# A change to a kernel

A Trainium2 kernel in raw Bass. Each change is traced through the code before it is run; then its result is given, and at the end why.

## The inputs

The reference program's inputs, by name, type and shape:

~~~text
L0_attn_x: float32 [8, 1024, 256]
L0_attn_Wq: float32 [256, 256]
L0_attn_Wk: float32 [256, 256]
L0_attn_Wv: float32 [256, 256]
L0_attn_Wo: float32 [256, 256]
L0_attn_Wa: float32 [256, 16]
L0_attn_ba: float32 [16]
L0_attn_Wb: float32 [256, 16]
L0_attn_bb: float32 [16]
L0_attn_Wgd: float32 [256, 128]
L0_attn_Wgu: float32 [128, 256]
L0_attn_rms_w: float32 [16, 16]
L0_attn_qcw: float32 [256, 4]
L0_attn_qcb: float32 [256]
L0_attn_kcw: float32 [256, 4]
L0_attn_kcb: float32 [256]
L0_attn_vcw: float32 [256, 4]
L0_attn_vcb: float32 [256]
L0_ffn_gate_w: float32 [256, 8]
L0_ffn_w1: float32 [8, 256, 512]
L0_ffn_b1: float32 [8, 512]
L0_ffn_ln1_g: float32 [8, 512]
L0_ffn_ln1_b: float32 [8, 512]
L0_ffn_w2: float32 [8, 512, 256]
L0_ffn_b2: float32 [8, 256]
L0_ffn_ln_g: float32 [256]
L0_ffn_ln_b: float32 [256]
~~~

## The kernel

This version passes the check below. Parts that the changes do not touch are left out, as marked.

~~~python
from contextlib import ExitStack
import concourse.bass as bass
from concourse import mybir
F32 = mybir.dt.float32
F16 = mybir.dt.float16
I32 = mybir.dt.int32
ALU = mybir.AluOpType
ACT = mybir.ActivationFunctionType
AX = mybir.AxisListType.X
P = 128
B, T, D = 8, 1024, 256
H, DH = 16, 16
E, HID = 8, 512
TB = 128
NB = T // TB
KC = D // P
MC = HID // P
TAPS = 4
HALO = TAPS - 1
GRP = 3 * KC
HB = B // 2
HT = HB * TB
NG = NB * B
NTOK = NG * P
ROWS = 512
TILES = 2 * NTOK // ROWS + E - 1
SLOTS = TILES * ROWS
XW = D + 1
BIG = 32768.0
RING = 4
UNITS = 2 * GRP + 2 + 2 + 4
STORED = UNITS - 2
GT = 8
NGT = TB // GT
STEP = 9
LN_EPS = 1e-5
RMS_EPS = 1e-6
NORM_MIN = 1e-12
HEAD_STEPS = 3 * 2 + 2 + 3 * 3 + 6
OUT_STEPS = 3
GROUP_STEPS = GT * STEP + OUT_STEPS
BLOCK_STEPS = 4 + 3 * 3
MAGIC = float(0x5F3759DF)
def bass_delta_moe(nc, x, wqkv, cw, wab, wgd, wgu, wo, gate, w1, w2, b2, rows, cols, out):
    ctx = ExitStack()
    with ctx:
        def sb(name, shape, dt=F32):
            return ctx.enter_context(nc.sbuf_tensor(name, shape, dt))
        def ps(name, shape, dt=F32):
            return ctx.enter_context(nc.psum_tensor(name, shape, dt))
        def sem(name):
            return ctx.enter_context(nc.semaphore(name))
        def dram(name, shape, dt=F32):
            return nc.dram_tensor(name, shape, dt, kind="Internal").ap()
# ... lines 55 to 60 left out
        xs_dram = dram("xs_scratch", (SLOTS, XW))
        ys_dram = dram("ys_scratch", (SLOTS, D))
        z_dram = dram("z_scratch", (NG, P, D))
        ecol_dram = dram("ecol_scratch", (E, P, 2 * MC))
# ... lines 65 to 75 left out
        CONSTS = (1.5, -1.0)
# ... lines 77 to 80 left out
        WPW = KC * TAPS * 3 * D
# ... lines 82 to 94 left out
        NCOL = cols.shape[1]
# ... lines 96 to 99 left out
        ECOL = 3 * MC
# ... lines 101 to 104 left out
        w_mean = sb("w_mean", [P, E * KC])
        x_in = sb("x_in", [P, RING, D])
        xn_row = sb("xn_row", [P, RING, D])
        xhl = sb("xhl", [P, RING, 2 * D], F16)
        junk = sb("junk", [P, 2, HID])
        stat = sb("stat", [P, RING, 6])
        rowpair = sb("rowpair", [P, RING, 2, XW])
        xT_flat = sb("xT", [P, 2 * 2 * KC * B * (HALO + TB)], F16)
        xT = xT_flat[:, :].rearrange("p (a h k b t) -> p a h k b t", a=2, h=2, k=KC, b=B)
# ... lines 114 to 133 left out
        posf = sb("posf", [P, 2, NG])
        posi = sb("posi", [P, 2, NG], I32)
        wsel = sb("wsel", [P, 2, NG])
        kq = sb("kq", [P, 2, 2, DH, TB])
# ... lines 138 to 151 left out
        cmp_flat = head_tmp[:, :, :].rearrange("p a b -> p (a b)").bitcast(F16)
        HG = NG // 2
        cmp_gt = cmp_flat[:, 0:HG * E * E].rearrange("p (b e f) -> p b e f", b=HG, e=E)
        cmp_eq = cmp_flat[:, HG * E * E:2 * HG * E * E].rearrange("p (b e f) -> p b e f", b=HG, e=E)
        ks = sb("ks", [P, DH])
        qs = sb("qs", [P, GT, DH])
        upd = sb("upd", [P, GT, DH])
        o_t1 = sb("o_t1", [P, GT, DH])
        o_t2 = sb("o_t2", [P, GT, DH])
        o_ms = sb("o_ms", [P, TB])
        o_r = sb("o_r", [P, TB])
        o_n = sb("o_n", [P, TB])
        W1W = 2 * 2 * KC * HID
        w1_sb = wp_flat[:, 0:W1W].rearrange("p (s h k c) -> p s h k c", s=2, h=2, k=KC)
        w2_sb = wp_flat[:, W1W:W1W + 2 * 2 * MC * D].bitcast(F32).rearrange("p (s m d) -> p s m d", s=2, m=MC)
        XTW = 2 * 2 * KC * ROWS
        xt_e = xT_flat[:, 0:XTW].rearrange("p (s k h r) -> p s k h r", s=2, k=KC, h=2)
        x_e = xT_flat[:, XTW:XTW + 2 * 2 * MC * XW].bitcast(F32).rearrange("p (s c w) -> p s c w", s=2, c=MC)
        x_e16 = xT_flat[:, XTW:XTW + 2 * 2 * MC * XW].rearrange("p (s c w) -> p s c w", s=2, c=MC)
        ecol_sb = sb("ecol_sb", [P, 2, 2, MC])
        brow1 = sb("brow1", [2, 2, HID], F16)
        brow2 = sb("brow2", [2, 2, D], F16)
        w_slot = sb("w_slot", [P, 2, MC])
        ssq = sb("ssq", [P, 8])
        svar = sb("svar", [P, 8])
        srstd = sb("srstd", [P, 8])
        t_sb = sb("t_sb", [P, 2, HID])
        act_sb = sb("act_sb", [P, 2, MC, 2 * P])
        y_sb = sb("y_sb", [P, 2, 2, D])
        fstat = sb("fstat", [P, RING, 6])
        s_sb = sb("s_sb", [P, 2, D])
        oT_v = wp_flat[:, 0:2 * KC * B * TB].bitcast(F32).rearrange("p (g b t) -> p g b t", g=KC, b=B)
        x_ps = ps("x_ps", [P, 2, 2, HT], F16)
        h_ps = ps("h_ps", [P, 2, HT])
        t_ps = ps("t_ps", [P, MC, 2 * P])
        y_ps = ps("y_ps", [P, 2, D])
        l_ps = ps("l_ps", [P, HT])
        def unit_ps(i):
            return h_ps[:, i, :] if i < 2 else t_ps[:, 2 * (i - 2):2 * (i - 1), :].rearrange("p a b -> p (a b)")
        xtr_ps = x_ps[:, :, 0, :].rearrange("p r (h k t) -> p r h k t", h=2, k=KC)
        so_ps = (y_ps[:, 0, :], l_ps[:, 0:D])
        names = """w_in w1_raw0 w1_raw1 w1_free w1_split w1_out const_ready wsplit setup_done
        b1_ps b1_ready b1_out b1_in brow_split brow_out zero_out dsetup
        x_in0 x_in1 x_in2 x_in3 xn_out0 xn_out1 xn_out2 xn_out3 xh_out0 xh_out1 xh_out2 xh_out3
        xsum xneg xctr xsq xstat xpow xn_ready xhi_ready xlo_ready halo_done tr_full tr_free lg_full lg_free
        u_full u_free gd_ready stage_out0 stage_out1 stage_out2 stage_out3
        heads_in head_step step block_step o_ready o_out
        gmax gexp dgate sel_ready pre_full ddisp pos_ready et_ready
        pair_in0 pair_in1 pair_in2 pair_in3 pair_w scat0 scat1 scat2 scat3
        xe_in0 xe_in1 w1_e0 w1_e1 w2_e0 w2_e1 x_tr x_ev wt_done h_full sq_done var_done r_done t_done t_tr g_done y_full y_ev y_out0 y_out1
        fx_in0 fx_in1 fx_in2 fx_in3 ga0 ga1 ga2 ga3 f_add f_acc fsum fneg fctr fsum2 fvar frstd z_norm fmul z_ready z_silu
        z_out0 z_out1 z_out2 z_out3
        og_in oT_in og_done s_full s_free ax_in0 ax_in1 ax_in2 ax_in3 a_mul res_done out0 out1 out2 out3""".split()
        s = {n: sem(n) for n in names}
        def ring(name, n=RING):
            return [s[f"{name}{i}"] for i in range(n)]
        x_in_s, xn_out_s, xh_out_s, stage_out_s = ring("x_in"), ring("xn_out"), ring("xh_out"), ring("stage_out")
        pair_in_s, scat_s, fx_in_s, ga_s = ring("pair_in"), ring("scat"), ring("fx_in"), ring("ga")
        z_out_s, ax_in_s, out_s = ring("z_out"), ring("ax_in"), ring("out")
        w1_raw_s, xe_in_s, w1_e_s, w2_e_s, y_out_s = ring("w1_raw", 2), ring("xe_in", 2), ring("w1_e", 2), ring("w2_e", 2), ring("y_out", 2)
        N_CONST = 13 + len(CONSTS)
        N_IN = 9
        N_STORE = NB * STORED
        def stage_index(tau, w):
            return tau * STORED + (w if w < 2 * GRP else w - 2)
        kq_flat = kq[:, :, :, :, :].rearrange("p a b d t -> p (a b d t)")
        taps_b = kq_flat[:, 0:TAPS * 3 * D].rearrange("p (k c) -> p k c", k=TAPS)
        wqkv_raw = kq_flat[:, TAPS * 3 * D:(TAPS + KC) * 3 * D].rearrange("p (k c) -> p k c", k=KC)
        pair_flat = rowpair[:, :, :, :].rearrange("p r a w -> p (r a w)")
        wtap = pair_flat[:, 0:3 * D]
        wgd_raw = pair_flat[:, 3 * D:3 * D + KC * P].rearrange("p (k c) -> p k c", k=KC)
        wab_raw = pair_flat[:, 3 * D + KC * P:3 * D + KC * P + KC * 2 * H].rearrange("p (k c) -> p k c", k=KC)
        brow32 = pair_flat[0:E, 1100:1100 + HID + D]
        y_flat = y_sb[:, :, :, :].rearrange("p a c d -> p (a c d)")
        brow16 = t_sb[:, :, :].rearrange("p a b -> p (a b)").bitcast(F16)[0:E, 0:2 * (HID + D)].rearrange("p (h c) -> p h c", h=2)
        w1_raw = y_flat.rearrange("p (s h) -> p s h", s=2)
        w1_ctr = s_sb[:, :, :].rearrange("p s d -> p (s d)")
        w1_parts = head_tmp[:, :, :].rearrange("p a b -> p (a b)").bitcast(F16)[:, 0:2 * KC * HID].rearrange(
            "p (h k c) -> p h k c", h=2, k=KC)
        zeros = act_sb[:, :, :, :].rearrange("p a m t -> p (a m t)")[:, 0:MC * XW].rearrange("p (c w) -> p c w", c=MC)
        block = ctx.enter_context(nc.Block())
        def tile_of(dram_, n):
            tau, b = n // B, n % B
            return dram_[b, tau * TB:(tau + 1) * TB, :]
        @block.sync
        def _(sp):
            sp.dma_start(cols_sb[:, :], cols).then_inc(s["w_in"], 16)
            sp.dma_start(rows_sb[:, :, :], rows.rearrange("(o r) d -> o r d", o=1).broadcast_to([P, 2, D])).then_inc(s["w_in"], 16)
            sp.dma_start(taps_b, cw.rearrange("(o k) c -> o k c", o=1).broadcast_to([P, TAPS, 3 * D])).then_inc(s["w_in"], 16)
            sp.dma_start(wqkv_raw, wqkv.rearrange("(k p) c -> p k c", p=P)).then_inc(s["w_in"], 16)
            sp.dma_start(wgd_raw, wgd.rearrange("(k p) c -> p k c", p=P)).then_inc(s["w_in"], 16)
            sp.dma_start(wab_raw, wab.rearrange("(k p) c -> p k c", p=P)).then_inc(s["w_in"], 16)
            sp.dma_start(wgu_sb[:, :], wgu).then_inc(s["w_in"], 16)
            sp.dma_start(wo_sb[:, :, :], wo.rearrange("(k p) c -> p k c", p=P)).then_inc(s["w_in"], 16)
            sp.dma_start(gate_sb[:, :, :], gate.rearrange("(k p) c -> p k c", p=P)).then_inc(s["w_in"], 16)
            for n in range(RING):
                sp.dma_start(x_in[:, n, :], tile_of(x, n)).then_inc(x_in_s[n], 16)
            sp.wait_ge(s["b1_ready"], 1)
            sp.dma_start(b1_dram.rearrange("e (m p) -> p (e m)", p=P), b1_ctr[:, :, :].rearrange("p e m -> p (e m)"),
                         allow_slow_non_contiguous=True).then_inc(s["b1_out"], 16)
            sp.dma_start(ecol_dram.rearrange("e p c -> p e c"),
# ... lines 253 to 264 left out
            def row_step(n):
                sl = n % RING
                sp.wait_ge(s["xn_ready"], n + 1)
                if n + RING < NG:
                    sp.dma_start(x_in[:, sl, :], tile_of(x, n + RING)).then_inc(x_in_s[sl], 16)
                sp.dma_start(xn_dram[n], xn_row[:, sl, :]).then_inc(xn_out_s[sl], 16)
                sp.wait_ge(s["xlo_ready"], n + 1)
                sp.dma_start(xh_dram[n], xhl[:, sl, :].bitcast(F32)).then_inc(xh_out_s[sl], 16)
            def unit_store(tau, w):
# ... lines 274 to 283 left out
                elif w < 2 * GRP + 4:
                    half = w - 2 * GRP - 2
                    for which in range(2):
                        dst = ab_dram[tau, which, half * HB:(half + 1) * HB, :, :]
                        sp.dma_start(dst.rearrange("b h t -> h b t"),
                                     src[which * H:(which + 1) * H, :].rearrange("p (b t) -> p b t", b=HB)).then_inc(done, 8 * 2)
                else:
                    half, g = (w - 2 * GRP - 4) // 2, w % 2
                    sp.dma_start(gate_dram[tau, g, :, half * HT:(half + 1) * HT], src).then_inc(done, 16)
            def stage_total(slot, upto):
                n = 0
                for i in range(slot, upto, RING):
                    w = i % STORED
                    n += 32 if 2 * GRP <= w < 2 * GRP + 2 else 16
                return n
            def load_heads(tau):
                par = tau % 2
                for sl in range(RING):
                    sp.wait_ge(stage_out_s[sl], stage_total(sl, (tau + 1) * STORED))
                if tau >= 2:
                    sp.wait_ge(s["o_out"], (tau - 1) * 16)
                for src, dst in ((1, kq[:, par, 0, :, :]), (0, kq[:, par, 1, :, :]), (2, bv[:, par, :, :])):
                    sp.dma_start(dst.rearrange("p d t -> p (d t)"),
                                 qkv_dram[tau, src].rearrange("b (h d) t -> (b h) (d t)", h=H)).then_inc(s["heads_in"], 16)
                for which, dst in ((0, decay[:, par, :]), (1, beta[:, par, :])):
                    sp.dma_start(dst, ab_dram[tau, which].rearrange("b h t -> (b h) t")).then_inc(s["heads_in"], 16)
            def store_o(tau):
                sp.wait_ge(s["o_ready"], tau + 1)
                sp.dma_start(o_dram[tau].rearrange("b (h j) t -> (b h) (j t)", h=H),
                             kq[:, tau % 2, 1, :, :].rearrange("p j t -> p (j t)")).then_inc(s["o_out"], 16)
# ... lines 314 to 317 left out
            for tau in range(NB):
                for w in range(UNITS):
                    unit_store(tau, w)
                    if tau + 1 < NB and 2 <= w < 2 + B:
                        row_step((tau + 1) * B + w - 2)
                    if tau == 0 and w == 4:
                        sp.wait_ge(s["brow_split"], 2)
                        sp.dma_start(brow_dram, brow16).then_inc(s["brow_out"], 16)
# ... lines 326 to 337 left out
            def pair_load(g):
                sl = g % RING
                if g >= RING:
                    sp.wait_ge(scat_s[sl], g // RING * 32)
                for a in range(2):
                    sp.dma_start(rowpair[:, sl, a, 0:D], xh_dram[g]).then_inc(pair_in_s[sl], 16)
            for g in range(RING):
                pair_load(g)
# ... lines 346 to 355 left out
            def load_rows(k):
                sl = k % 2
                if k >= 2:
                    sp.wait_ge(s["x_tr"], 2 * (k - 1))
                    sp.wait_ge(s["wt_done"], k - 1)
                sp.dma_start(x_e[:, sl, :, :], xs_dram.rearrange("(k c p) w -> k p c w", c=MC, p=P)[k]).then_inc(xe_in_s[sl], 16)
            def load_w1(k):
# ... lines 363 to 366 left out
                sp.dma_start(w1_sb[:, sl, :, :, :].rearrange("p h k c -> p (h k c)"),
                             w1_dram[bass.ds(e, 1)].rearrange("o p c -> (o p) c")).then_inc(w1_e_s[sl], 16)
                sp.dma_start(brow1[:, sl, :], brow_dram[bass.ds(e, 1), :, 0:HID].rearrange("o h c -> (o h) c")).then_inc(w1_e_s[sl], 16)
                if k >= 2:
                    sp.wait_ge(s["y_full"], 4 * (k - 1))
                sp.dma_start(ecol_sb[:, sl, :, :].rearrange("p n m -> p (n m)"),
                             ecol_dram[bass.ds(e, 1)].rearrange("o p c -> (o p) c")).then_inc(w2_e_s[sl], 16)
                sp.dma_start(w2_sb[:, sl, :, :],
                             w2[bass.ds(e, 1)].rearrange("o (m p) d -> p (o m) d", p=P)).then_inc(w2_e_s[sl], 16)
                sp.dma_start(brow2[:, sl, :], brow_dram[bass.ds(e, 1), :, HID:HID + D].rearrange("o h c -> (o h) c")).then_inc(w2_e_s[sl], 16)
            ys_view = ys_dram.rearrange("(u c p) d -> u p c d", c=2, p=P)
            def store_y(u):
                sp.wait_ge(s["y_ev"], 2 * u + 2)
                sp.dma_start(ys_view[u], y_sb[:, u % 2, :, :]).then_inc(y_out_s[u % 2], 16)
# ... lines 381 to 395 left out
            def xn_load(g):
                sl = g % RING
                if g >= RING:
                    sp.wait_ge(s["z_silu"], g - RING + 1)
                sp.dma_start(x_in[:, sl, :], xn_dram[g]).then_inc(fx_in_s[sl], 16)
            for g in range(RING):
                xn_load(g)
            for g in range(NG):
                sp.wait_ge(s["z_silu"], g + 1)
                sp.dma_start(z_dram[g], xhl[:, g % RING, :].bitcast(F32)).then_inc(z_out_s[g % RING], 16)
                if g + RING < NG:
# ... lines 407 to 409 left out
            def res_load(g):
                sl = g % RING
                if g >= RING:
                    sp.wait_ge(s["res_done"], g - RING + 1)
                sp.dma_start(x_in[:, sl, :], tile_of(x, g)).then_inc(ax_in_s[sl], 16)
                sp.dma_start(xn_row[:, sl, :], z_dram[g]).then_inc(ax_in_s[sl], 16)
            for g in range(RING):
                res_load(g)
            for tau in range(NB):
# ... lines 419 to 430 left out
                for b in range(B):
                    n = tau * B + b
                    sp.wait_ge(s["res_done"], n + 1)
                    sp.dma_start(tile_of(out, n), rowpair[:, n % RING, 0, 0:D]).then_inc(out_s[n % RING], 16)
                    if n + RING < NG:
                        res_load(n + RING)
# ... lines 437 to 439 left out
        def _(pe):
            def split3(out_, w_hi, w_lo, x_hi, x_lo, n, of):
                parts = ((w_hi, x_hi), (w_hi, x_lo), (w_lo, x_hi))
                for i, (a_, b_) in enumerate(parts):
                    last = nc.tensor.matmul(out_, a_, b_, start=(n == 0 and i == 0), stop=(n == of - 1 and i == 2))
                return last
            pe.wait_ge(s["const_ready"], N_CONST)
# ... lines 447 to 451 left out
            def transposes(n):
                sl = n % RING
                pe.wait_ge(s["xlo_ready"], n + 1)
                if n >= 2:
                    pe.wait_ge(s["tr_free"], n - 1)
                for h in range(2):
                    for k in range(KC):
                        last = nc.tensor.transpose(xtr_ps[:, n % 2, h, k, :], xhl[:, sl, h * D + k * P:h * D + (k + 1) * P], ident16[:, :])
                last.then_inc(s["tr_full"], 1)
            def xpart(tau, h, k, half):
                return xT[:, tau % 2, h, k, half * HB:(half + 1) * HB, HALO:]
            def unit(tau, w):
# ... lines 464 to 480 left out
                elif w < 2 * GRP + 4:
                    half = w - 2 * GRP - 2
                    for k in range(KC):
                        last = split3(o_[0:2 * H, :].rearrange("p (b t) -> p b t", b=HB), wab_hi[:, k, :], wab_lo[:, k, :],
                                      xpart(tau, 0, k, half), xpart(tau, 1, k, half), k, KC)
                else:
                    half, g = (w - 2 * GRP - 4) // 2, w % 2
                    pe.wait_ge(s["gd_ready"], tau * 2 + half + 1)
# ... lines 489 to 492 left out
            for tau in range(NB):
# ... lines 494 to 496 left out
                for b in range(B):
                    for k in range(KC):
                        xh, xl = xT[:, tau % 2, 0, k, b, HALO:], xT[:, tau % 2, 1, k, b, HALO:]
                        for i, (a_, b_) in enumerate(((xh, gate_hi), (xh, gate_lo), (xl, gate_hi), (xl, gate_lo))):
                            last = nc.tensor.matmul(l_ps[:, b * E:(b + 1) * E], a_, b_[:, k, :],
                                                    start=k == 0 and i == 0, stop=k == KC - 1 and i == 3)
                last.then_inc(s["lg_full"], 1)
                for w in range(UNITS):
                    unit(tau, w)
                    if tau + 1 < NB and 2 <= w < 2 + B:
                        transposes((tau + 1) * B + w - 2)
            pe.wait_ge(s["sel_ready"], 1)
# ... lines 509 to 513 left out
            def rows_in(k):
                sl = k % 2
                pe.wait_ge(xe_in_s[sl], 16 * (k // 2 + 1))
                for j in range(KC):
                    if k >= 1:
                        pe.wait_ge(s["x_ev"], 2 * (k - 1) + j + 1)
                    else:
                        pe.wait_ge(s["tr_free"], NG)
                    for h in range(2):
# ... lines 523 to 526 left out
            def hidden(u):
# ... lines 528 to 532 left out
                for c in range(2):
# ... lines 534 to 536 left out
                    for j in range(KC):
                        for i, (h, wh) in enumerate(((0, 0), (0, 1), (1, 0))):
                            nc.tensor.matmul(h_ps[:, c, :], xt_e[:, sl, j, h, r], w1_sb[:, sl, wh, j, :],
                                             start=j == 0 and i == 0, stop=False)
                    nc.tensor.matmul(h_ps[:, c, :], ones16[:, :], brow1[:, sl, :], start=False, stop=True).then_inc(s["h_full"], 1)
            def turn(u):
                if u >= 1:
                    pe.wait_ge(s["g_done"], MC * u)
                for c in range(2):
                    pe.wait_ge(s["t_done"], 2 * u + c + 1)
                    for m in range(MC):
                        last = nc.tensor.transpose(t_ps[:, m, c * P:(c + 1) * P], t_sb[:, c, m * P:(m + 1) * P], ident[:, :])
                        if c == 1:
                            last.then_inc(s["t_tr"], 1)
                        elif m == MC - 1:
                            last.then_inc(s["t_tr"], 1)
# ... lines 553 to 568 left out
            for u in range(2 * TILES):
# ... lines 570 to 572 left out
                expert_out(u)
                if u % 2 == 0 and u // 2 + 1 < TILES:
                    rows_in(u // 2 + 1)
            pe.wait_ge(s["y_ev"], 4 * TILES)
# ... lines 577 to 586 left out
        def _(act):
            A = nc.scalar.activation
            act.wait_ge(s["setup_done"], 1)
            act.wait_ge(s["b1_ready"], 1)
            def stats(n):
                sl = n % RING
                act.wait_ge(x_in_s[sl], (n // RING + 1) * 16)
                if n >= RING:
                    act.wait_ge(s["xn_ready"], n - RING + 1)
                A(junk[:, 0, 0:D], x_in[:, sl, :], ACT.Identity, accum_out=stat[:, sl, 0:1]).then_inc(s["xsum"], 1)
                act.wait_ge(s["xsum"], n + 1)
                A(stat[:, sl, 1:2], stat[:, sl, 0:1], ACT.Copy, scale=-1.0 / D).then_inc(s["xneg"], 1)
                act.wait_ge(s["xneg"], n + 1)
                A(x_in[:, sl, :], x_in[:, sl, :], ACT.Identity, bias=stat[:, sl, 1:2]).then_inc(s["xctr"], 1)
                act.wait_ge(s["xctr"], n + 1)
                A(junk[:, 0, 0:D], x_in[:, sl, :], ACT.Square, accum_out=stat[:, sl, 2:3]).then_inc(s["xsq"], 1)
                act.wait_ge(s["xsq"], n + 1)
                A(stat[:, sl, 3:4], stat[:, sl, 2:3], ACT.Copy, scale=1.0 / D, bias=LN_EPS).then_inc(s["xstat"], 1)
            def norm(n):
                sl = n % RING
                act.wait_ge(s["xpow"], n + 1)
                if n >= RING:
                    act.wait_ge(xn_out_s[sl], n // RING * 16)
                    act.wait_ge(xh_out_s[sl], n // RING * 16)
                    act.wait_ge(s["tr_full"], n - RING + 1)
                A(xn_row[:, sl, :], x_in[:, sl, :], ACT.Copy, scale=stat[:, sl, 4:5]).then_inc(s["xn_ready"], 1)
                act.wait_ge(s["xn_ready"], n + 1)
                A(xhl[:, sl, 0:D], xn_row[:, sl, :], ACT.Copy).then_inc(s["xhi_ready"], 1)
            def columns(n):
                tau, b = n // B, n % B
                act.wait_ge(s["tr_full"], n + 1)
                if tau >= 2 and b == 0:
                    act.wait_ge(s["u_full"], (tau - 1) * UNITS - 4)
                    act.wait_ge(s["halo_done"], tau)
                A(xT[:, tau % 2, :, :, b, HALO:].rearrange("p h k t -> p (h k) t"),
                  xtr_ps[:, n % 2, :, :, :].rearrange("p h k t -> p (h k) t"), ACT.Copy).then_inc(s["tr_free"], 1)
            def unit(tau, w):
# ... lines 624 to 640 left out
                elif w < 2 * GRP + 4:
                    A(stage[0:2 * H, st % RING, :], o_[0:2 * H, :], ACT.Sigmoid, bias=ab_b).then_inc(s["u_free"], 1)
                else:
                    A(stage[:, st % RING, :], o_, ACT.Sigmoid).then_inc(s["u_free"], 1)
            def stage_total(slot, upto):
                n = 0
                for i in range(slot, upto, RING):
                    w = i % STORED
                    n += 32 if 2 * GRP <= w < 2 * GRP + 2 else 16
                return n
            for n in range(B + 3):
# ... lines 652 to 674 left out
            def rows_ev(k):
                sl = k % 2
                act.wait_ge(xe_in_s[sl], 16 * (k // 2 + 1))
                if k >= 2:
                    act.wait_ge(s["y_ev"], 4 * (k - 1))
                A(w_slot[:, sl, :], x_e[:, sl, :, D:D + 1].rearrange("p c w -> p (c w)"), ACT.Copy).then_inc(s["wt_done"], 1)
                for j in range(KC):
                    act.wait_ge(s["x_tr"], 2 * k + j + 1)
                    if k >= 2:
                        act.wait_ge(s["h_full"], 4 * (k - 1))
                    A(xt_e[:, sl, j, :, :].rearrange("p h r -> p (h r)"), x_ps[:, j, :, :].rearrange("p h r -> p (h r)"),
                      ACT.Copy).then_inc(s["x_ev"], 1)
            def squares(u):
                for c in range(2):
                    q = 2 * u + c
                    act.wait_ge(s["h_full"], q + 1)
                    if q >= 8:
                        act.wait_ge(s["r_done"], q - 7)
                    A(junk[:, c, :], h_ps[:, c, :], ACT.Square, accum_out=ssq[:, q % 8:q % 8 + 1]).then_inc(s["sq_done"], 1)
                for c in range(2):
                    q = 2 * u + c
                    act.wait_ge(s["r_done"], q + 1)
                    if u >= 1:
                        act.wait_ge(s["t_tr"], 5 * u)
                    A(t_sb[:, c, :], h_ps[:, c, :], ACT.Copy, scale=srstd[:, q % 8:q % 8 + 1]).then_inc(s["t_done"], 1)
            def gelu(u):
                k = u // 2
                sl = k % 2
                if u % 2 == 0:
                    act.wait_ge(w2_e_s[sl], 48 * (k // 2 + 1))
                if u >= 2:
                    act.wait_ge(s["y_full"], 2 * (u - 1))
                for m in range(MC):
                    act.wait_ge(s["t_tr"], 5 * u + (m // 2) * 2 + 3)
                    A(act_sb[:, u % 2, m, :], t_ps[:, m, :], ACT.Gelu, bias=ecol_sb[:, sl, 1, m:m + 1],
                      scale=ecol_sb[:, sl, 0, m:m + 1]).then_inc(s["g_done"], 1)
            def out_ev(u):
                k, hf = u // 2, u % 2
                if u >= 2:
                    act.wait_ge(y_out_s[u % 2], 16 * (u // 2))
                for c in range(2):
                    act.wait_ge(s["y_full"], 2 * u + 2)
                    A(y_sb[:, u % 2, c, :], y_ps[:, c, :], ACT.Copy, scale=w_slot[:, k % 2, 2 * hf + c:2 * hf + c + 1]).then_inc(s["y_ev"], 1)
            act.wait_ge(s["zero_out"], TILES * 16)
            act.wait_ge(s["brow_out"], 16)
            act.wait_ge(s["w1_out"], 16 * (E + 1))
            act.wait_ge(s["pos_ready"], 1)
            rows_ev(0)
            squares(0)
            for u in range(2 * TILES):
                gelu(u)
                if u + 1 < 2 * TILES:
                    squares(u + 1)
                out_ev(u)
                if u % 2 == 0 and u // 2 + 1 < TILES:
                    rows_ev(u // 2 + 1)
            def fstats(g):
                sl = g % RING
                st = fstat[:, sl, :]
                act.wait_ge(s["f_acc"], g + 1)
                A(junk[:, 0, 0:D], x_in[:, sl, :], ACT.Identity, accum_out=st[:, 0:1]).then_inc(s["fsum"], 1)
                act.wait_ge(s["fsum"], g + 1)
                A(st[:, 1:2], st[:, 0:1], ACT.Copy, scale=-1.0 / D).then_inc(s["fneg"], 1)
                act.wait_ge(s["fneg"], g + 1)
                A(x_in[:, sl, :], x_in[:, sl, :], ACT.Identity, bias=st[:, 1:2]).then_inc(s["fctr"], 1)
                act.wait_ge(s["fctr"], g + 1)
                A(junk[:, 0, 0:D], x_in[:, sl, :], ACT.Square, accum_out=st[:, 2:3]).then_inc(s["fsum2"], 1)
                act.wait_ge(s["fsum2"], g + 1)
                A(st[:, 3:4], st[:, 2:3], ACT.Copy, scale=1.0 / D, bias=LN_EPS).then_inc(s["fvar"], 1)
            def fscale(g):
                sl = g % RING
                act.wait_ge(s["frstd"], g + 1)
                A(x_in[:, sl, :], x_in[:, sl, :], ACT.Copy, scale=fstat[:, sl, 4:5]).then_inc(s["z_norm"], 1)
            def fsilu(g):
                sl = g % RING
                act.wait_ge(s["z_ready"], g + 1)
                if g >= RING:
                    act.wait_ge(z_out_s[sl], g // RING * 16)
                A(xhl[:, sl, :].bitcast(F32), x_in[:, sl, :], ACT.Silu).then_inc(s["z_silu"], 1)
            for i in range(NG + 2):
                if i < NG:
                    fstats(i)
                if 1 <= i < NG + 1:
                    fscale(i - 1)
                if i >= 2:
                    fsilu(i - 2)
            for n in range(NG):
                act.wait_ge(s["s_full"], n + 1)
                if n >= 2:
                    act.wait_ge(s["a_mul"], n - 1)
                A(s_sb[:, n % 2, :], so_ps[n % 2], ACT.Copy).then_inc(s["s_free"], 1)
        @block.gpsimd
        def _(pool):
            G = nc.gpsimd
            G.memset(ident[:, :], 0.0).then_inc(s["const_ready"], 1)
            G.memset(tri[:, :], 1.0).then_inc(s["const_ready"], 1)
            G.memset(below[:, :, :], 1.0).then_inc(s["const_ready"], 1)
            G.memset(seg[:, :, :], 1.0).then_inc(s["const_ready"], 1)
            pool.wait_ge(s["const_ready"], 4)
            G.affine_select(out=ident[:, :], in_=ident[:, :], compare_op=ALU.not_equal, fill=1.0, base=0,
                            pattern=[[-1, P]], channel_multiplier=1).then_inc(s["const_ready"], 1)
            G.affine_select(out=tri[:, :], in_=tri[:, :], compare_op=ALU.is_gt, fill=0.0, base=0,
                            pattern=[[1, P]], channel_multiplier=-1).then_inc(s["const_ready"], 1)
            G.affine_select(out=below[:, :, :], in_=below[:, :, :], compare_op=ALU.is_gt, fill=0.0, base=0,
                            pattern=[[1, E], [-1, E]], channel_multiplier=0).then_inc(s["const_ready"], 1)
            G.memset(seg[:, :, 0:1], 0.0).then_inc(s["const_ready"], 1)
            G.memset(over_hid[:, :], 1.0 / HID).then_inc(s["const_ready"], 1)
            G.memset(ones[:, :], 1.0).then_inc(s["const_ready"], 1)
            G.memset(ones16[:, :], 1.0).then_inc(s["const_ready"], 1)
            G.memset(minus_half[:, :], -0.5).then_inc(s["const_ready"], 1)
# ... lines 785 to 790 left out
            def split(hi, lo, full):
                nonlocal n
                G.tensor_copy(hi, full).then_inc(s["wsplit"], 1)
                pool.wait_ge(s["wsplit"], n + 1)
                G.tensor_tensor(lo, full, hi, ALU.subtract).then_inc(s["wsplit"], 1)
                n += 2
# ... lines 797 to 806 left out
            for g in range(KC):
                G.tensor_scalar(wo_sb[:, g, :], wo_sb[:, g, :], rms_col[:, g:g + 1], None, ALU.mult).then_inc(s["wsplit"], 1)
                n += 1
            G.memset(xT[:, 1, :, :, :, TB:], 0.0).then_inc(s["wsplit"], 1)
# ... lines 811 to 820 left out
            def halo(tau):
                par = tau % 2
                if tau > 0:
                    pool.wait_ge(s["tr_free"], tau * B)
                if tau >= 2:
                    pool.wait_ge(s["u_full"], (tau - 1) * UNITS - 4)
                G.tensor_copy(xT[:, par, :, :, :, 0:HALO].rearrange("p h k b t -> p (h k b) t"),
                              xT[:, 1 - par, :, :, :, TB:].rearrange("p h k b t -> p (h k b) t")).then_inc(s["halo_done"], 1)
            def rstd_of(n):
                sl = n % RING
                pool.wait_ge(s["xstat"], n + 1)
                G.tensor_tensor(stat[:, sl, 4:5], stat[:, sl, 3:4], minus_half[:, 0:1], ALU.pow).then_inc(s["xpow"], 1)
            def low(n):
                sl = n % RING
                pool.wait_ge(s["xhi_ready"], n + 1)
                G.tensor_tensor(xhl[:, sl, D:2 * D], xn_row[:, sl, :], xhl[:, sl, 0:D], ALU.subtract).then_inc(s["xlo_ready"], 1)
            for tau in range(NB):
                if tau == 0:
                    halo(0)
                for b in range(B + 1):
                    if b < B:
                        rstd_of(tau * B + b)
                    if b >= 1:
                        low(tau * B + b - 1)
                if tau + 1 < NB:
                    halo(tau + 1)
                if tau == 0:
                    pool.wait_ge(s["b1_in"], 32)
                    G.tensor_copy(brow16[:, 0, :], brow32).then_inc(s["brow_split"], 1)
                    pool.wait_ge(s["brow_split"], 1)
                    G.tensor_tensor(brow16[:, 1, :], brow32, brow16[:, 0, :], ALU.subtract).then_inc(s["brow_split"], 1)
            pool.wait_ge(s["pos_ready"], 1)
            pool.wait_ge(s["zero_out"], TILES * 16)
            for g in range(NG):
                sl = g % RING
                if g >= RING:
                    pool.wait_ge(scat_s[sl], g // RING * 32)
                pool.wait_ge(pair_in_s[sl], 32 * (g // RING + 1))
                for a in range(2):
                    G.tensor_copy(rowpair[:, sl, a, D:D + 1], wsel[:, a, g:g + 1]).then_inc(s["pair_w"], 1)
                pool.wait_ge(s["pair_w"], 2 * g + 2)
                for a in range(2):
                    G.indirect_dma_start(xs_dram, bass.IndirectOffsetOnAxis(posi[:, a, g:g + 1], 0), rowpair[:, sl, a, :],
                                         None).then_inc(scat_s[sl], 16)
            for q in range(4 * TILES):
                c = slice(q % 8, q % 8 + 1)
                pool.wait_ge(s["sq_done"], q + 1)
                if q >= 8:
                    pool.wait_ge(s["t_done"], q - 7)
                G.tensor_scalar(svar[:, c], ssq[:, c], 1.0 / HID, LN_EPS, ALU.mult, ALU.add).then_inc(s["var_done"], 1)
                pool.wait_ge(s["var_done"], q + 1)
                G.tensor_tensor(srstd[:, c], svar[:, c], minus_half[:, 0:1], ALU.pow).then_inc(s["r_done"], 1)
            for q in range(2):
                pool.wait_ge(y_out_s[q], TILES * 16)
            def gather(g):
                sl = g % RING
                if g >= RING:
                    pool.wait_ge(s["f_acc"], g - RING + 1)
                for a in range(2):
                    G.indirect_dma_start(rowpair[:, sl, a, 0:D], None, ys_dram,
                                         bass.IndirectOffsetOnAxis(posi[:, a, g:g + 1], 0)).then_inc(ga_s[sl], 16)
            def add_up(g):
                sl = g % RING
                pool.wait_ge(ga_s[sl], 32 * (g // RING + 1))
                pool.wait_ge(fx_in_s[sl], 16 * (g // RING + 1))
                G.tensor_tensor(x_in[:, sl, :], x_in[:, sl, :], rowpair[:, sl, 0, 0:D], ALU.add).then_inc(s["f_add"], 1)
                pool.wait_ge(s["f_add"], g + 1)
                G.tensor_tensor(x_in[:, sl, :], x_in[:, sl, :], rowpair[:, sl, 1, 0:D], ALU.add).then_inc(s["f_acc"], 1)
            def frstd(g):
                sl = g % RING
                pool.wait_ge(s["fvar"], g + 1)
                G.tensor_tensor(fstat[:, sl, 4:5], fstat[:, sl, 3:4], minus_half[:, 0:1], ALU.pow).then_inc(s["frstd"], 1)
            def affine(g):
                sl = g % RING
                pool.wait_ge(s["z_norm"], g + 1)
                G.tensor_tensor(x_in[:, sl, :], x_in[:, sl, :], rows_sb[:, 0, :], ALU.mult).then_inc(s["fmul"], 1)
                pool.wait_ge(s["fmul"], g + 1)
                G.tensor_tensor(x_in[:, sl, :], x_in[:, sl, :], rows_sb[:, 1, :], ALU.add).then_inc(s["z_ready"], 1)
            for g in range(3):
                gather(g)
            add_up(0)
            for i in range(NG + 1):
                if i + 3 < NG:
                    gather(i + 3)
                if i + 1 < NG:
                    add_up(i + 1)
                if i < NG:
                    frstd(i)
                if i >= 1:
                    affine(i - 1)
            for n in range(NG):
                tau, b = n // B, n % B
                sl = n % RING
                if b == 0:
                    pool.wait_ge(s["og_in"], 16 * (tau + 1))
                    pool.wait_ge(s["oT_in"], 32 * (tau + 1))
                    for half in range(2):
                        r = slice(half * HT, (half + 1) * HT)
                        G.tensor_tensor(og[:, :, r], og[:, :, r],
                                        oT_v[:, :, half * HB:(half + 1) * HB, :].rearrange("p g b t -> p g (b t)"), ALU.mult).then_inc(s["og_done"], 1)
                pool.wait_ge(ax_in_s[sl], 32 * (n // RING + 1))
                pool.wait_ge(s["s_free"], n + 1)
                G.tensor_tensor(xn_row[:, sl, :], xn_row[:, sl, :], s_sb[:, n % 2, :], ALU.mult).then_inc(s["a_mul"], 1)
                pool.wait_ge(s["a_mul"], n + 1)
                if n >= RING:
                    pool.wait_ge(out_s[sl], n // RING * 16)
                G.tensor_tensor(rowpair[:, sl, 0, 0:D], xn_row[:, sl, :], x_in[:, sl, :], ALU.add).then_inc(s["res_done"], 1)
        @block.vector
        def _(dve):
            V = nc.vector
            d = [0]
            def setup(ins):
                ins.then_inc(s["dsetup"], 1)
                d[0] += 1
                dve.wait_ge(s["dsetup"], d[0])
            dve.wait_ge(s["w_in"], N_IN * 16)
            dve.wait_ge(s["b1_ps"], 1)
            setup(V.tensor_reduce(b1_mean[:, :], l_ps[:, 0:E * MC].rearrange("p (e m) -> p e m", m=MC), AX, ALU.add))
            V.tensor_tensor(b1_ctr[:, :, :], b1_col,
                            b1_mean[:, :].rearrange("p (e o) -> p e o", o=1).broadcast_to([P, E, MC]),
                            ALU.subtract).then_inc(s["b1_ready"], 1)
            for e in range(E):
                for k in range(KC):
                    c = e * KC + k
                    dve.wait_ge(w1_raw_s[k], (e + 1) * 16)
                    setup(V.tensor_reduce(w_mean[:, c:c + 1], w1_raw[:, k, :], AX, ALU.add))
                    setup(V.tensor_scalar(w_mean[:, c:c + 1], w_mean[:, c:c + 1], 1.0 / HID, None, ALU.mult))
                    V.tensor_scalar(w1_ctr, w1_raw[:, k, :], w_mean[:, c:c + 1], None, ALU.subtract).then_inc(s["w1_free"], 1)
                    dve.wait_ge(s["w1_free"], c + 1)
                    if e:
                        dve.wait_ge(s["w1_out"], (e + 1) * 16)
                    setup(V.tensor_copy(w1_parts[:, 0, k, :], w1_ctr))
                    if k == KC - 1:
                        V.tensor_tensor(w1_parts[:, 1, k, :], w1_ctr, w1_parts[:, 0, k, :], ALU.subtract).then_inc(s["w1_split"], 1)
                        dve.wait_ge(s["w1_split"], e + 1)
                    else:
                        setup(V.tensor_tensor(w1_parts[:, 1, k, :], w1_ctr, w1_parts[:, 0, k, :], ALU.subtract))
            setup(V.memset(state[:, 0, :, :], 0.0))
            dve.wait_ge(s["setup_done"], 1)
            dve.wait_ge(s["const_ready"], N_CONST)
            dve.wait_ge(s["w1_out"], (E + 1) * 16)
            def heads(tau, par):
# ... lines 963 to 965 left out
                def go(ins):
                    ins.then_inc(s["head_step"], 1)
                    n[0] += 1
                    dve.wait_ge(s["head_step"], hs + n[0])
                def dot(out_, a_, b_):
                    go(V.tensor_tensor(head_tmp[:, :, :], a_, b_, ALU.mult))
                    go(V.tensor_reduce(out_, head_tmp[:, :, :].rearrange("p d t -> p t d"), AX, ALU.add))
# ... lines 973 to 975 left out
                dot(c_qk[:, par, :], k_, q_)
                go(V.tensor_scalar(head_norm[:, :, :], head_norm[:, :, :], NORM_MIN, None, ALU.max))
                go(V.tensor_scalar(r_kq[:, :, :].bitcast(I32), head_norm[:, :, :].bitcast(I32), -0.5, MAGIC, ALU.mult, ALU.add))
                for _ in range(3):
# ... lines 980 to 992 left out
            def go(ins):
                ins.then_inc(s["dgate"], 1)
                gn[0] += 1
                dve.wait_ge(s["dgate"], gn[0])
            def last_of(ap, n):
                shape = list(ap.shape) + [n]
                return ap.rearrange("p a (b o) -> p a b o", o=1).broadcast_to(shape) if len(ap.shape) == 3 else \
                    ap.rearrange("p (a o) -> p a o", o=1).broadcast_to(shape)
            def gating(hf):
# ... lines 1002 to 1013 left out
                go(V.tensor_reduce(sl_, cmp_gt, AX, ALU.add))
                go(V.tensor_scalar(sl_, sl_, 1.5, None, ALU.is_lt))
                dve.wait_ge(s["gexp"], hf + 1)
                go(V.tensor_tensor(ex, sl_, ex, ALU.mult))
# ... lines 1018 to 1020 left out
            def flat(ap):
                return ap.rearrange("p a b -> p (a b)")
            def dispatch():
# ... lines 1024 to 1029 left out
                NT = NTOK // ROWS
# ... lines 1031 to 1039 left out
                go(V.tensor_reduce(etile_f[:, :], c3, AX, ALU.add))
                go(V.tensor_scalar(etile_f[:, :], etile_f[:, :], float(E - 1), None, ALU.min))
                V.tensor_copy(etile[:, :], etile_f[:, :]).then_inc(s["et_ready"], 1)
                go(V.tensor_scalar(bt_e[:, :], bt_e[:, :], float(ROWS), None, ALU.mult))
                go(V.tensor_tensor(cum[:, :, :], cum[:, :, :], last_of(bt_e[:, :], NG), ALU.add))
                pos = shifted
                go(V.tensor_tensor(pos[:, :, :], l_ps[:, :].rearrange("p (g e) -> p g e", e=E), cum[:, :, :].rearrange("p e g -> p g e"), ALU.add))
                hit = expd
                for a in range(2):
                    off, op, back = ((-BIG, ALU.min, BIG), (1.0, ALU.max, -1.0))[a]
                    go(V.scalar_tensor_tensor(out=flat(hit[:, :, :]), in0=flat(pos[:, :, :]), scalar=off, in1=flat(sel[:, :, :]), op0=ALU.add, op1=ALU.mult))
                    go(V.tensor_reduce(posf[:, a, :], hit[:, :, :], AX, op))
                    go(V.tensor_scalar(posf[:, a, :], posf[:, a, :], back, None, ALU.add))
                    go(V.tensor_tensor(hit[:, :, :], pos[:, :, :], last_of(posf[:, a, :], E), ALU.is_equal))
                    go(V.tensor_tensor(hit[:, :, :], hit[:, :, :], comb[:, :, :], ALU.mult))
                    go(V.tensor_reduce(wsel[:, a, :], hit[:, :, :], AX, ALU.add))
                V.tensor_copy(posi[:, :, :], posf[:, :, :]).then_inc(s["pos_ready"], 1)
            def recurrence(tau, par):
                heads(tau, par)
                k_all, q_all = kq[:, par, 0, :, :], kq[:, par, 1, :, :]
                with dve.Fori(0, NGT) as grp:
                    base = (grp + tau * NGT) * GROUP_STEPS
                    n = [0]
                    def do(ins):
                        ins.then_inc(s["step"], 1)
                        n[0] += 1
                        return n[0]
                    def done(k_):
                        dve.wait_ge(s["step"], 1 + OUT_STEPS + base + k_)
                    for i in range(GT):
                        t = bass.ds(grp * GT + i, 1)
                        S_in, S_out = state[:, i % 2, :, :], state[:, (i + 1) % 2, :, :]
                        k_t = k_all[:, :, t].rearrange("p i o -> p o i").broadcast_to([P, DH, DH])
                        q_t = q_all[:, :, t].rearrange("p i o -> p o i")
                        hw = DH // 2
                        done(n[0] if i else -OUT_STEPS)
                        a1 = do(V.tensor_tensor(prod_k[:, :, :], S_in, k_t, ALU.mult))
                        do(V.tensor_tensor(prod_q[:, 0:hw, :], S_in[:, 0:hw, :], q_t.broadcast_to([P, hw, DH]), ALU.mult))
# ... lines 1078 to 1091 left out
                        do(V.scalar_tensor_tensor(out=S_out, in0=S_in, scalar=decay[:, par, t], in1=outer[:, :, :],
                                                  op0=ALU.mult, op1=ALU.add))
                    ts_ = bass.ds(grp * GT, GT)
                    def per_token(ap):
                        return ap[:, par, ts_].rearrange("p (t o) -> p t o", o=1).broadcast_to([P, GT, DH])
# ... lines 1097 to 1105 left out
                def go_(ins):
                    ins.then_inc(s["block_step"], 1)
                    n[0] += 1
                    dve.wait_ge(s["block_step"], bs + n[0])
# ... lines 1110 to 1131 left out
def kernel(**inputs):
# ... lines 1133 to 1135 left out
    a = {k[3:]: np.asarray(v) for k, v in inputs.items()}
    f = {k[5:] if k.startswith("attn_") else k[4:] + "_f": v for k, v in a.items()}
    def by_partition(v, chunks):
        return v.reshape(chunks, P).T
# ... lines 1140 to 1156 left out
    for name, v in arrays.items():
        v = np.ascontiguousarray(v)
        maps[f"in_{name}"] = v
        args.append(nc.dram_tensor(f"in_{name}", v.shape, mybir.dt.from_np(v.dtype), kind="ExternalInput").ap())
    out = nc.dram_tensor("out_0", f["x"].shape, F32, kind="ExternalOutput").ap()
# ... lines 1162 to 1165 left out
~~~

## The check

Each version is built for the chip and then run in the instruction-level simulator with its race detector on. The run must end, and the outputs must be finite and agree with the reference within bounds. A version can fail by a data race, a semaphore race, a deadlock, NaN or inf, wrong values, a read of memory that it has not written, or a refusal by the build. The simulator fills memory that was never written with NaN and refuses most reads of bytes that still belong to an earlier tile.

## Change 1, to the kernel above

~~~diff
--- before.py
+++ after.py
@@ -199,7 +199,7 @@
         gmax gexp dgate sel_ready pre_full ddisp pos_ready et_ready
         pair_in0 pair_in1 pair_in2 pair_in3 pair_w scat0 scat1 scat2 scat3
         xe_in0 xe_in1 w1_e0 w1_e1 w2_e0 w2_e1 x_tr x_ev wt_done h_full sq_done var_done r_done t_done t_tr g_done y_full y_ev y_out0 y_out1
-        fx_in0 fx_in1 fx_in2 fx_in3 ga0 ga1 ga2 ga3 f_add f_acc fsum fneg fctr fsum2 fvar frstd z_norm fmul z_ready z_silu
+        fx_in0 fx_in1 fx_in2 fx_in3 ga0 ga1 ga2 ga3 fsum fneg fctr fsum2 fvar frstd z_norm fmul z_ready z_silu
         z_out0 z_out1 z_out2 z_out3
         og_in oT_in og_done s_full s_free ax_in0 ax_in1 ax_in2 ax_in3 a_mul res_done out0 out1 out2 out3""".split()
         s = {n: sem(n) for n in names}
@@ -731,7 +731,7 @@
             def fstats(g):
                 sl = g % RING
                 st = fstat[:, sl, :]
-                act.wait_ge(s["f_acc"], g + 1)
+                act.wait_ge(ga_s[sl], 32 * (g // RING + 1))
                 A(junk[:, 0, 0:D], x_in[:, sl, :], ACT.Identity, accum_out=st[:, 0:1]).then_inc(s["fsum"], 1)
                 act.wait_ge(s["fsum"], g + 1)
                 A(st[:, 1:2], st[:, 0:1], ACT.Copy, scale=-1.0 / D).then_inc(s["fneg"], 1)
@@ -872,20 +872,14 @@
                 G.tensor_tensor(srstd[:, c], svar[:, c], minus_half[:, 0:1], ALU.pow).then_inc(s["r_done"], 1)
             for q in range(2):
                 pool.wait_ge(y_out_s[q], TILES * 16)
-            def gather(g):
+            def gather(g, a):
                 sl = g % RING
-                if g >= RING:
-                    pool.wait_ge(s["f_acc"], g - RING + 1)
-                for a in range(2):
-                    G.indirect_dma_start(rowpair[:, sl, a, 0:D], None, ys_dram,
-                                         bass.IndirectOffsetOnAxis(posi[:, a, g:g + 1], 0)).then_inc(ga_s[sl], 16)
-            def add_up(g):
-                sl = g % RING
-                pool.wait_ge(ga_s[sl], 32 * (g // RING + 1))
-                pool.wait_ge(fx_in_s[sl], 16 * (g // RING + 1))
-                G.tensor_tensor(x_in[:, sl, :], x_in[:, sl, :], rowpair[:, sl, 0, 0:D], ALU.add).then_inc(s["f_add"], 1)
-                pool.wait_ge(s["f_add"], g + 1)
-                G.tensor_tensor(x_in[:, sl, :], x_in[:, sl, :], rowpair[:, sl, 1, 0:D], ALU.add).then_inc(s["f_acc"], 1)
+                if a == 0:
+                    pool.wait_ge(fx_in_s[sl], 16 * (g // RING + 1))
+                else:
+                    pool.wait_ge(ga_s[sl], 32 * (g // RING) + 16)
+                G.indirect_dma_start(x_in[:, sl, :], None, ys_dram, bass.IndirectOffsetOnAxis(posi[:, a, g:g + 1], 0),
+                                     compute_op=ALU.add).then_inc(ga_s[sl], 16)
             def frstd(g):
                 sl = g % RING
                 pool.wait_ge(s["fvar"], g + 1)
@@ -897,13 +891,14 @@
                 pool.wait_ge(s["fmul"], g + 1)
                 G.tensor_tensor(x_in[:, sl, :], x_in[:, sl, :], rows_sb[:, 1, :], ALU.add).then_inc(s["z_ready"], 1)
             for g in range(3):
-                gather(g)
-            add_up(0)
+                gather(g, 0)
+            for g in range(2):
+                gather(g, 1)
             for i in range(NG + 1):
                 if i + 3 < NG:
-                    gather(i + 3)
-                if i + 1 < NG:
-                    add_up(i + 1)
+                    gather(i + 3, 0)
+                if i + 2 < NG:
+                    gather(i + 2, 1)
                 if i < NG:
                     frstd(i)
                 if i >= 1:
~~~

### Trace

1. The diff, hunk by hunk.
- Names: semaphores `f_add` and `f_acc` are removed.
- `fstats` on ACT: the wait on `f_acc >= g + 1` becomes `ga_s[sl] >= 32 * (g // RING + 1)`, before the read of `x_in[:, sl, :]`.
- Pool helpers: `gather(g)` into `rowpair` and `add_up(g)` are replaced by `gather(g, a)`, an indirect DMA with `compute_op=ALU.add` straight into `x_in[:, sl, :]`. Its waits are `fx_in_s[sl] >= 16 * (g // RING + 1)` for a = 0 and `ga_s[sl] >= 32 * (g // RING) + 16` for a = 1.
- Pool loop: the prologue issues `gather(0..2, 0)` and `gather(0..1, 1)`. Trip i issues `gather(i + 3, 0)` and `gather(i + 2, 1)`, then `frstd(i)`, then `affine(i - 1)`.

2. Names. The printed uses of `f_add` and `f_acc` were in `fstats`, `gather` and `add_up`, and all are gone. No printed line still looks them up.

3. Legality of the new DMA. The Trainium skill's DMA page puts per-element accumulate on SWDGE only, issued from GpSimd, and `G.indirect_dma_start` is that queue. Source `ys_dram` rows are 256 fp32 and destination `x_in[:, sl, :]` is 128 by 256 fp32, so no cast is involved. Each destination element is named once: partition p takes one row. The offsets `posi[:, a, g:g + 1]` are the ones used before.

4. Do the two accumulates on one slot overlap? The same page warns that an accumulate reads its destination and writes it later, so another access of those bytes must wait on the full completion. For g = 0, a = 0 waits `fx_in_s[0] >= 16`, which is the whole of `xn_load(0)`. It then raises `ga_s[0]` to 16. a = 1 waits `ga_s[0] >= 16`, and only a = 0 can have supplied that, since a = 1 is not yet issued. It raises the value to 32. `fstats(0)` waits 32. The chain load, add, add, read is closed for the first trip.

5. Can `ga_s[0]` be met by a later tile's increments? For g = 4, a = 0 would need `fx_in_s[0] >= 32`, which needs `xn_load(4)`, which needs `z_silu >= 1`, which follows `fstats(0)`. So no increment of tile 4 can precede the wait of tile 0. No shared-semaphore hazard arises.

6. Waits lost with the removed block. `f_acc >= g - RING + 1` protected `rowpair`, which the gathers no longer write. `fx_in_s` moved from `add_up` to `gather(g, 0)`. The pool's wait for `y_out_s` at `TILES * 16` still stands before the first gather, so `ys_dram` is complete for both halves.

7. The move of the `fx_in_s` wait changes where Pool blocks. Question: at each trip, can the load that `gather(i + 3, 0)` awaits be finished by work already past on Pool?
 - Prologue: `gather(0,0)`, `gather(1,0)`, `gather(2,0)` wait 16 on slots 0, 1, 2. SP issues `xn_load(0..3)` with no `z_silu` wait because g < RING. Then `gather(0,1)` and `gather(1,1)` wait 16 on `ga_s[0]` and `ga_s[1]`. All are met.
 - i = 0: `gather(3,0)` waits `fx_in_s[3] >= 16`, met. `gather(2,1)` waits `ga_s[2] >= 16`, met. `frstd(0)` waits `fvar >= 1`, given by ACT's `fstats(0)` once `ga_s[0]` is 32. `affine` is not called, since `i >= 1` is false.
 - i = 1: `i + 3 = 4 < NG` (NG = 64). `gather(4,0)` has sl = 0 and waits `fx_in_s[0] >= 16 * (4 // 4 + 1) = 32`. The value is 16 after `xn_load(0)`.

8. Who raises `fx_in_s[0]` to 32? It is `xn_load(4)` on SP, whose own line is `sp.wait_ge(s["z_silu"], g - RING + 1)`, that is `z_silu >= 1`. Its call site is after `sp.wait_ge(s["z_silu"], g + 1)` with g = 0 in the store loop. The statement under `if g + RING < NG` is left out, but the printed prologue covers only g = 0..3, and the helper's internal wait holds wherever it is called.

9. Who raises `z_silu` to 1? `fsilu(0)` on ACT, after `act.wait_ge(s["z_ready"], 1)`. ACT reaches it at its i = 2, after `fstats(0..2)` and `fscale(0..1)`. `z_ready` is incremented only at the end of `affine`, on Pool. `affine(0)` stands in Pool's trip i = 1, below `gather(4,0)`. Pool cannot pass the wait inside `gather(4,0)` to reach it.
 The circle is: Pool at `fx_in_s[0] >= 32`, SP at `z_silu >= 1`, ACT short of `z_ready >= 1`, Pool's `affine(0)` behind the first wait.

10. Could ACT stop even earlier, and does that open a way out? `fstats(1)` needs `ga_s[1] >= 32`, issued in the prologue. `fstats(2)` needs `ga_s[2] >= 32`, from `gather(2,1)` at i = 0. `fscale(0)` needs `frstd >= 1`, from i = 0. `fscale(1)` needs `frstd(1)`, which also sits behind `gather(4,0)` in trip 1. So ACT in fact stops at `fscale(1)`, before `fsilu(0)`. This adds a second edge to the same circle and frees nothing.

11. Did the earlier order have the same circle? There `gather(4)` at i = 1 waited `f_acc >= 1`, already given by `add_up(0)`. The `fx_in_s[0] >= 32` wait came in `add_up(4)` at i = 3, after `affine(0)` at i = 1 and `affine(1)` at i = 2. At i = 3, `fsilu(0)` needs `fstats(2)` and `fscale(1)`, both fed by trips up to 2. The two trips of slack are what the new placement lacks.

12. Remaining places. The residual phase writes `rowpair[:, sl, 0, 0:D]` after all of this, and is not reached. The middle and last trips of the gather loop are not reached either; for g = 63 the arithmetic would be `fx_in_s[3] >= 256`, consistent with 16 loads per slot.

13. Weighing. The bytes and counts of the accumulating gathers are ordered, and no race precedes trip 1 in the printed lines. The circle in steps 7 to 10 depends on no timing: every schedule brings Pool to `gather(4,0)` with `fx_in_s[0]` at 16 and `affine(0)` still unissued. The forecast is a hang at the start of the final normalisation phase.

Verdict before the run: it deadlocks (chance of passing: 3 in 100).

### Result

The version deadlocked.

~~~text
DeadlockException: Deadlock detected!
simulate(): machine quiescent with 62 timeline(s) still parked — deadlock:
  core 0 I-11147: parked on SemWait { wait: SyncWait { sync_type: semaphore, id: 217, ant_name: Some("og_done"), wait_mode: sem_ge_imm, wait_value: Some(1), wait_reg: None }, receive_overhead_ns: 29 }
  core 0 I-15593: parked on SemWait { wait: SyncWait { sync_type: semaphore, id: 206, ant_name: Some("frstd"), wait_mode: sem_ge_imm, wait_value: Some(2), wait_reg: None }, receive_overhead_ns: 8 }
[cut]
~~~

## Trying a fix

Steps 7 to 10 found it: the `frstd` wait for 2 is ACT in `fscale(1)`, the stop step 10 names; `og_done` for 1 likely waits downstream, and the rest is cut. `gather(i + 3, 0)` must follow `frstd(i)` and `affine(i - 1)` in its trip.

~~~diff
--- before.py
+++ after.py
@@ -896,6 +896,4 @@
                 gather(g, 1)
             for i in range(NG + 1):
-                if i + 3 < NG:
-                    gather(i + 3, 0)
                 if i + 2 < NG:
                     gather(i + 2, 1)
@@ -904,4 +902,6 @@
                 if i >= 1:
                     affine(i - 1)
+                if i + 3 < NG:
+                    gather(i + 3, 0)
             for n in range(NG):
                 tau, b = n // B, n % B
~~~

At the end of trip i, `gather(i + 3, 0)` needs `fsilu(i - 1)`. ACT gets there through `fstats(i + 1)`, `fscale(i)` and `affine(i - 1)`, whose Pool work is all issued by then. `gather(i + 2, 1)` finds its first half issued one trip earlier, or in the prologue. Counts stay unchanged. The remaining risk is a race or wrong sum in the accumulating gathers, hidden so far by the hang; their full-count waits make that unlikely. Chance of passing: 89 in 100.

The patched version passed the check.

The run confirms that the moved line ends the circle and that the accumulating gathers pass with their waits; the patched version was not run on a chip. The patch cures the fault and keeps the whole change. From `gather(4, 0)` on, Pool waits at the end of a trip for the reload behind `fsilu(i - 1)`. "must follow" applies from i = 1, since `gather(3, 0)` needs only a prologue load. The `og_done` reading guesses at a left-out waiter.

## Why change 1 failed

The deciding rule comes from the code: a wait that stands, on its own queue, ahead of an increment it depends on, through other engines on the way, never ends. Before the change, Pool waited for the reload of slot 0 in `add_up(4)`, after `frstd(1)` and `affine(0)`, which protected these lines. The Trainium skill's page on debugging hangs names unsatisfiable semaphore waits as a cause of hangs, so a chip would hang too; not run.

The trace in hindsight. The forecast was right. Steps 7 to 10 decide the case and hold; step 10 names the stop of ACT that the message shows. Step 8 touched the left-out statement under `if g + RING < NG` but rested on the printed wait inside `xn_load`, which holds at any call site. The patched version keeps the accumulating gathers and the waits of steps 4 and 5, so the simulator accepts that ordering.

To carry over. When a wait moves earlier in a software-pipelined loop, follow its producer through the other engines for the first trip that reuses a ring slot, and check that no increment it needs stands below the wait on the same queue.
